# A change to a kernel

A Trainium2 kernel in raw Bass for eight cores. Each change is traced through the code before it is run; then its result is given, and at the end why.

## The inputs

From the reference program:

~~~python
kernel_name = 'mk_conv_seq_d4_conv_nhwc256_r4_e3513c'
~~~

The reference program's inputs, by name, type and shape, before any split over the cores:

~~~text
x: float32 [8, 56, 56, 64]
L0_conv_w_theta: float32 [64, 32]
L0_conv_b_theta: float32 [32]
L0_conv_w_phi: float32 [64, 32]
L0_conv_b_phi: float32 [32]
L0_conv_w_g: float32 [64, 32]
L0_conv_b_g: float32 [32]
L0_conv_w_out: float32 [32, 64]
L0_conv_b_out: float32 [64]
L1_conv_Wq: float32 [64, 64]
L1_conv_Wk: float32 [64, 64]
L1_conv_Wv1: float32 [64, 64]
L1_conv_Wv2: float32 [64, 64]
L1_conv_Wo: float32 [64, 64]
L1_conv_W1: float32 [64, 128]
L1_conv_b1: float32 [128]
L1_conv_W2: float32 [128, 64]
L1_conv_b2: float32 [64]
L1_conv_g_agg: float32 [64]
L1_conv_be_agg: float32 [64]
L1_conv_g_out: float32 [64]
L1_conv_be_out: float32 [64]
L2_conv_wqkv1: float32 [384, 64]
L2_conv_a1: float32 [1, 16]
L2_conv_g1: float32 [64]
L2_conv_b1: float32 [64]
L2_conv_wqkv2: float32 [384, 64]
L2_conv_a2: float32 [1, 16]
L2_conv_g2: float32 [64]
L2_conv_b2: float32 [64]
L2_conv_wqkv3: float32 [384, 64]
L2_conv_a3: float32 [1, 16]
L2_conv_g3: float32 [64]
L2_conv_b3: float32 [64]
L2_conv_wqkv4: float32 [384, 64]
L2_conv_a4: float32 [1, 16]
L2_conv_g4: float32 [64]
L2_conv_b4: float32 [64]
L2_conv_proj_w: float32 [64, 320]
L2_conv_proj_b: float32 [64]
L2_conv_gp: float32 [64]
L2_conv_bp: float32 [64]
L2_conv_edge_skel: int32 [2, 49]
L2_conv_edge_cay: int32 [2, 120]
L3_conv_w1: float32 [2, 8, 8, 8]
L3_conv_b1: float32 [2, 8, 8]
L3_conv_w2: float32 [2, 8, 8, 8]
L3_conv_b2: float32 [2, 8, 8]
~~~

## The kernel

This version passes the check below. Parts that the changes do not touch are left out, as marked.

~~~python
from contextlib import ExitStack
import numpy as np
import concourse.bass as bass
from concourse import mybir
F32 = mybir.dt.float32
BF16 = mybir.dt.bfloat16
ALU = mybir.AluOpType
ACT = mybir.ActivationFunctionType
AX = mybir.AxisListType
CORES = 8
B, H, W, C = 1, 56, 56, 64
N = H * W
P = 128
def on_chip(nc, ctx, signals, stage):
    def buffer(name, shape, dt=F32):
        return ctx.enter_context(nc.sbuf_tensor(f"{stage}_{name}", shape, dt))
    def semaphore(name):
        return signals.enter_context(nc.semaphore(f"{stage}_{name}"))
    return buffer, semaphore, ctx.enter_context(nc.psum_tensor(f"{stage}_banks", [P, 8, 512], F32))
def shifted(ap, offset, dims):
    return bass.AP(ap.tensor, ap.offset + offset, [list(ap.ap[0])] + [list(d) for d in dims])
# ... lines 22 to 26 left out
def load_rows(queue, dst, x, first, rest):
    ROW, NT = 64, H // 2
# ... lines 29 to 35 left out
def nonlocal_stage(nc, signals, x, w_theta, b_theta, w_phi, b_phi, w_g, b_g, w_out, b_out, identity, ident, tokens, later):
    D = w_theta.shape[1]
    A = D + 1
    TT = 2 * W
    NT = N // TT
    ROW = 64
    NQ = 8 * W
    QC = N // NQ
    PER = NQ // TT
    KT = [P] * (N // P) + [N % P]
    NK = len(KT)
    PAIRS = (NK + 1) // 2
    UNITS = QC * PAIRS
# ... lines 49 to 59 left out
        first = c * PAIRS
# ... lines 61 to 75 left out
    BANK = [n % 8 if n < len(early) else SIDE_BANKS[(n - len(early)) % 3] for n in range(len(JOBS))]
# ... lines 77 to 82 left out
    with ExitStack() as ctx:
        sb, sem, ps = on_chip(nc, ctx, signals, "nl")
        ident_b = sb("ident_b", [P, P], BF16)
        w4 = [sb("w_theta4", [C + 1, 4, D]), sb("w_phi4", [C + 1, 4, D])]
        wg, wo = sb("wg", [C + 1, A]), sb("wo", [64 + A, C + 1])
# ... lines 88 to 109 left out
        CLEARED = 5
# ... lines 111 to 117 left out
        def _(pe):
# ... lines 119 to 123 left out
            def side_job(n):
                what, m = JOBS[n]
                bank = ps[:, BANK[n], :]
# ... lines 127 to 212 left out
            at = len(early)
# ... lines 214 to 227 left out
        def _(act):
            act.dma_start(ident[:, :], identity).then_inc(ident_in, 16)
            for t, w, v in ((w4[THETA], w_theta, b_theta), (w4[PHI], w_phi, b_phi)):
                act.dma_start(t[0:C, :, :], w.unsqueeze(1).broadcast_to([C, 4, D])).then_inc(w_in, 16)
                act.dma_start(t[C:C + 1, :, :], v.unsqueeze(0).unsqueeze(0).broadcast_to([1, 4, D])).then_inc(w_in, 16)
            act.wait_ge(cleared, 2)
            act.dma_start(wg[0:C, 0:D], w_g).then_inc(wg_in, 16)
            act.dma_start(wg[C:C + 1, 0:D], b_g.unsqueeze(0)).then_inc(wg_in, 16)
            for r in (0, 64):
                act.dma_start(wo[r:r + D, 0:C], w_out).then_inc(wo_in, 16)
                act.dma_start(wo[r + D:r + A, 0:C], b_out.unsqueeze(0)).then_inc(wo_in, 16)
            act.preload_act_table_set("natural_log_exp_and_others")
            def side_job(n):
                what, m = JOBS[n]
                bank = ps[:, BANK[n], :]
                if what in "TPGR":
                    act.wait_ge(side_mm, n + 1)
                if what == "T":
                    act.activation(xT[0:C, m * NQ:(m + 1) * NQ].rearrange("p (r w) -> p r w", w=W),
                                   bank[0:C, :].rearrange("p (r w) -> p r w", w=ROW)[:, :, 0:W], ACT.Copy).then_inc(act_out, 1)
                if what == "P":
                    which, c = m
                    act.activation(projected[which][:, c * NQ:(c + 1) * NQ], bank[:, 0:NQ], ACT.Copy).then_inc(act_out, 1)
                if what == "R":
                    act.activation(less[:, m * NQ:(m + 1) * NQ], bank[0:LESS, 0:NQ], ACT.Copy).then_inc(act_out, 1)
                if what == "G" and m == 0:
                    act.activation(g[:, 0:G, :], bank[:, 0:G * A].rearrange("p (m a) -> p m a", a=A), ACT.Copy).then_inc(act_out, 1)
                if what == "G" and m == 1:
                    act.activation(g[:, G:NK - 1, :], bank[:, 0:(NK - 1 - G) * A].rearrange("p (m a) -> p m a", a=A), ACT.Copy)
                    act.activation(g[0:KT[-1], NK - 1, :], bank[0:KT[-1], (NK - 1 - G) * A:(NK - G) * A], ACT.Copy).then_inc(act_out, 1)
            for n in range(len(early)):
                side_job(n)
            at = len(early)
            for n in range(UNITS + 1):
                if n < UNITS:
                    c, u = n // PAIRS, n % PAIRS
                    for m in pair(u):
# ... lines 265 to 268 left out
                        act.activation(probs[0:KT[m], i % 4, :], ps[0:KT[m], S_BANKS[i % 3], 0:NQ], ACT.Exp).then_inc(probs_ready, 1)
# ... lines 270 to 277 left out
        def _(dve):
            dve.memset(warm[:, :], 0.0).then_inc(warm_ready, 1)
            dve.memset(wg[:, :], 0.0).then_inc(cleared, 1)
            dve.memset(wo[:, :], 0.0).then_inc(cleared, 1)
# ... lines 282 to 285 left out
            dve.memset(wg[C:C + 1, D:A], 1.0).then_inc(made, 1)
            dve.memset(wo[D:A, C:C + 1], 1.0).then_inc(made, 1)
            dve.memset(wo[64 + D:64 + A, C:C + 1], 1.0).then_inc(made, 1)
            dve.wait_ge(ident_in, 16)
            dve.tensor_copy(ident_b[:, :], ident[:, :]).then_inc(ident_b_made, 1)
# ... lines 291 to 301 left out
            def maxima(c):
# ... lines 303 to 305 left out
                for n in range(PIECES):
                    dve.wait_ge(nmax_step, c * STEPS + 2 * n + 1)
                    ins = dve.tensor_copy(nmax_cols[:, :, :, n], rest.unsqueeze(2).broadcast_to([TT, PER, 2]))
                    if n == PIECES - 1:
                        ins.then_inc(nmax_ready, 1)
                        break
                    ins.then_inc(nmax_step, 1)
                    dve.wait_ge(nmax_step, c * STEPS + 2 * n + 2)
                    dve.tensor_tensor(left[:, n, :], rest, nmax_cols[:, :, 0, n], ALU.subtract).then_inc(nmax_step, 1)
                    rest = left[:, n, :]
            def sums_out(c):
                dve.wait_ge(pv_done, (c + 1) * PAIRS)
                for r in (0, 64):
                    ins = dve.tensor_copy(y[r:r + A, c % 2, :, 0:W], ps[r:r + A, 6 + c % 2, 0:NQ].rearrange("p (r w) -> p r w", w=W))
                ins.then_inc(y_ready, 1)
            def tokens_out(c, n):
# ... lines 322 to 326 left out
                dve.tensor_tensor(o[:, ts, :], pt[:, :, 0:C], rec[:, ts].unsqueeze(2).broadcast_to([P, PER, C]), ALU.mult).then_inc(dve_out, 1)
                dve.wait_ge(dve_out, emptied(n)[1])
                dve.tensor_tensor(o[:, ts, :], o[:, ts, :], x_in[:, ts, :], ALU.add).then_inc(out_ready, 1)
            for n in range(len(early)):
                side_job(n)
            at = len(early)
# ... lines 333 to 345 left out
def triangle_stage(nc, signals, tokens, turned_or_nodes, k):
    HEADS, DK = 8, 8
    HH = HEADS // 2
    ROW = 64
    TT = 2 * ROW
    NT = H // 2
    CH = 8 * W
    NC = N // CH
    JP = 64
    PAD = JP * W
    GR = 4
    IIS = H // GR
    UI = 8
    NU = H // UI
    WB = 3
    SC = IIS * W
# ... lines 362 to 378 stand in the diff
    HALVES = [slice(0, T2), slice(T2, NT)]
    GT = T2 // 2
# ... lines 381 to 387 stand in the diff
        third = turned_or_nodes
        xT = third[:, :]
        S = sb("S", [P, HH, JP, W])
        mx = sb("mx", [P, 2, 2, HW])
# ... lines 392 to 398 stand in the diff
        v1p, v2s = sb("v1p", [P, H, HH * DK]), sb("v2s", [P, HH, DK, W])
        stat = sb("stat", [P, 4, NT])
        km = area[:, 0:HH * N].rearrange("p (h n) -> p h n", h=HH)
# ... lines 402 to 412 stand in the diff
        behind = S[:, :, :, :].rearrange("p a j l -> p (a j l)")
        hid = behind[:, 0:NT * TT]
        t0, t1, h1, h2 = (behind[:, NT * TT + n * NT * C:NT * TT + (n + 1) * NT * C].rearrange("p (t c) -> p t c", c=C) for n in range(4))
        X = third.rearrange("p (k n t c) -> p k n t c", k=2, n=2, c=C)[:, :, 0]
        pads_cleared, v1s_cleared, woz_made = sem("pads_cleared"), sem("v1s_cleared"), sem("woz_made")
        prep_mm, prep_act, prep_dve, x_twice = sem("prep_mm"), sem("prep_act"), sem("prep_dve"), sem("x_twice")
        max_mm, max_out, max_step, less_ready = sem("max_mm"), sem("max_out"), sem("max_step"), sem("less_ready")
# ... lines 420 to 426 stand in the diff
            "h_ready", "hT_mm", "hT_out", "hid_mm", "hid_out", "f_mm", "out_ready"))
        block = ctx.enter_context(nc.Block())
        PADS = 2
        PREP = [("T", c) for c in range(NC)]
        for c in range(NC):
# ... lines 432 to 442 left out
        ALL_V = sum(PREP_BY[w](c) == "act" for w, c in PREP)
        def turned_by(p, tl):
            return "dve" if p == 0 and tl % 2 else "act"
        t_by = {"act": t_act, "dve": t_dve}
        def taken_turns(p, tl, e):
# ... lines 448 to 455 stand in the diff
            return e, p * OWNER.count(e) + OWNER[:u + 1].count(e)
        def buffer_of(p, u):
            e, count = made_units(p, u)
            return wv_[:, (count - 1) % WB, :, :, :] if e == "dve" else pool_wv[:, (count - 1) % POOL_WB, :, :, :]
        def buffer_before(p, u):
            e, count = made_units(p, u)
            depth = WB if e == "dve" else POOL_WB
            return [q * UNITS + v + 1 for q in range(HH) for v in range(UNITS) if made_units(q, v) == (e, count - depth)]
# ... lines 464 to 468 left out
        def _(pe):
# ... lines 470 to 524 left out
            def transposes(p, tls):
                if p == 0:
                    pe.wait_ge(exp_done, GROUPS)
                ring = len(FIRST_T_BANKS) if p == 0 else 2
                for tl in tls:
                    if tl >= ring:
                        e = turned_by(p, tl - ring)
                        pe.wait_ge(t_by[e], taken_turns(p, tl - ring, e))
                    for m in range(TL):
                        mm = pe.transpose(ps[0:JP, t_bank(p, tl), m * P:(m + 1) * P], shifted(S[:, slot(p), 0, :], TL * tl + m, [[W, JP]]), ident[:, :])
                    mm.then_inc(t_mm, 1)
# ... lines 536 to 574 stand in the diff
                hf, gp = n // 2, n % 2
                if n >= 2:
                    pe.wait_ge(wo_out, n - 1)
                for p in range(HH):
                    for m in range(2):
                        mm = pe.matmul(ps[64 * m:64 * m + C, n % 2, 0:HC], woz[:, 2 * gp + m, p, :], A[p][:, hf * HC:(hf + 1) * HC], start=(p == 0), stop=(p == HH - 1))
                mm.then_inc(wo_mm, 1)
            for n in range(4):
                if n % 2 == 0:
                    pe.wait_ge(wo_out, n + 2)
                for t in range(GT * n, GT * n + GT):
                    mm = pe.transpose(ps[0:TT, 2 + n, (t - GT * n) * C:(t - GT * n + 1) * C], yT[0:C, t * TT:(t + 1) * TT], ident[0:C, 0:C])
# ... lines 587 to 596 left out
            def hidden(c):
# ... lines 598 to 601 left out
                pe.matmul(ps[:, 6 + c % 2, 0:(b - a) * TT], w1[:, :], hT[:, a * TT:b * TT], start=True, stop=True).then_inc(hid_mm, 1)
# ... lines 603 to 618 left out
        def keys_queries(engine, e, values_out=None):
            for n, (what, c) in enumerate(PREP[:FIRST_V]):
                pt, cols = ps[:, PREP_BANK[n], :], slice(c * CH, (c + 1) * CH)
                if what == "T" and e == "act":
                    engine.wait_ge(prep_mm, n + 1)
                    engine.activation(xT[0:C, cols].rearrange("p (r w) -> p r w", w=W), pt[0:C, :].rearrange("p (r w) -> p r w", w=ROW)[:, :, 0:W], ACT.Copy).then_inc(prep_act, 1)
# ... lines 625 to 629 left out
                if what in "KQ" and PREP_BY[what](c) == e:
                    engine.wait_ge(prep_mm, n + 1)
                    if what == "K":
                        for m in range(HH):
                            ins = scaled_copy(engine, e, km[:, slot(m), cols], pt[:, 0:CH], smask[:, m:m + 1])
                    else:
                        ins = plain_copy(engine, e, qT[:, cols], pt[:, 0:CH])
                    ins.then_inc(prep_by[e], 1)
        def turns_out(engine, e, p, tl):
            engine.wait_ge(t_mm, p * NTL + tl + 1)
            for s in range(2):
                ins = plain_copy(engine, e, E[64 * s:64 * s + 64, p % 2, :, TL * tl:TL * tl + TL], ps[0:JP, t_bank(p, tl), :].rearrange("p (l s n) -> p s n l", l=TL, s=2)[:, s, 0:H, :])
            ins.then_inc(t_by[e], 1)
        @block.scalar
        def _(act):
            def values_out(n):
                c, pt = PREP[n][1], ps[:, PREP_BANK[n], :]
                act.wait_ge(prep_mm, n + 1)
                for s in range(2):
                    rows, cs = slice(64 * s, 64 * s + 64), slice(HH * DK * s, HH * DK * (s + 1))
                    act.activation(v1p[rows, 8 * c:8 * c + 8, :], pt[0:64, :].rearrange("p (i c) -> p i c", c=C)[:, :, cs], ACT.Copy)
                    ins = act.activation(v2s[rows, :, :, 8 * c:8 * c + 8].rearrange("p h d l -> p (h d) l"), pt[64:128, :].rearrange("p (l c) -> p c l", c=C)[:, cs, :], ACT.Copy)
                ins.then_inc(prep_act, 1)
            keys_queries(act, "act", values_out)
            for c in (3, 4):
                values_out(PREP_AT["V", c])
            for t in range(GROUPS):
                act.wait_ge(less_ready, t + 1)
# ... lines 658 to 703 stand in the diff
                for m in range(2):
                    ins = act.activation(shifted(yT[0:C, :], (2 * gp + m + hf * (IIS // 2) * GR) * ROW, [[GR * ROW, IIS // 2], [1, W]]),
                                         ps[64 * m:64 * m + C, n % 2, 0:HC].rearrange("p (i l) -> p i l", l=W), ACT.Copy)
                ins.then_inc(wo_out, 1)
            def squares(h, n, half_):
                act.wait_ge(centred, 2 * n + half_ + 1)
                act.activation(t1[:, HALVES[half_], :], h[:, HALVES[half_], :], ACT.Square).then_inc(squared, 1)
            def reciprocal_roots(n, half_):
                ts = HALVES[half_]
                act.wait_ge(var_ready, 2 * n + half_ + 1)
                act.activation(stat[:, 3, ts], stat[:, 2, ts], ACT.Ln).then_inc(log_ready, 1)
                act.wait_ge(log_ready, 2 * n + half_ + 1)
                act.activation(stat[:, 3, ts], stat[:, 3, ts], ACT.Exp, scale=-0.5).then_inc(rstd_ready, 1)
# ... lines 717 to 720 left out
            for h_ in range(2):
                cs = range(h_ * FT_HALF, (h_ + 1) * FT_HALF)
                def hidden_out(c):
                    a, b = FT[c]
                    act.wait_ge(hid_mm, c + 1)
                    act.activation(hid[:, a * TT:b * TT], ps[:, 6 + c % 2, 0:(b - a) * TT], ACT.Relu, bias=b1c[:, 0:1]).then_inc(hid_out, 1)
                for c in cs:
                    a, b = FT[c]
                    act.wait_ge(hT_mm, c + 1)
                    act.activation(hT[0:C, a * TT:b * TT], ps[0:C, c % 2, 0:(b - a) * TT], ACT.Copy).then_inc(hT_out, 1)
                    if c > cs[0]:
                        hidden_out(c - 1)
                hidden_out(cs[-1])
            for h_ in range(2):
# ... lines 735 to 741 stand in the diff
            v = values[:, DH * dh:DH * dh + DH, :].unsqueeze(1).broadcast_to([P, UI, DH, W])
            return engine.tensor_tensor(buffer_of(p, u), e, v, ALU.mult)
        @block.gpsimd
        def _(pool):
            pool.memset(qT[:, N:PAD], 0.0).then_inc(pads_cleared, 1)
            pool.memset(S[:, :, H:JP, :], 0.0).then_inc(pads_cleared, 1)
            pool.memset(v1s_[:, 0:DK + V1S], 0.0).then_inc(v1s_cleared, 1)
            pool.wait_ge(s_mm, GROUPS)
            pool.memset(v1s_[:, DK + V1S:], 0.0).then_inc(v1s_cleared, 1)
            pool.wait_ge(prep_act, ALL_V)
            for p in range(HH):
                for e in ("act", "dve"):
                    pool.wait_ge(t_by[e], taken_turns(p, NTL - 1, e))
# ... lines 755 to 757 left out
        def _(dve):
# ... lines 759 to 768 left out
                dve.wait_ge(max_step, 1)
                dve.tensor_tensor(mx[:, 0, 0, :], mx[:, 0, 0, :], mx[:, 0, 1, :], ALU.max).then_inc(max_step, 1)
            def less_maxima():
                dve.wait_ge(max_step, 2)
                for t in range(GROUPS):
                    dve.wait_ge(s_mm, t + 1)
# ... lines 775 to 789 stand in the diff
            for tl in range(NTL):
                if turned_by(0, tl) == "dve":
# ... lines 792 to 811 stand in the diff
                ins.then_inc(ln, 1)
                steps += 1
            def spread(src, dst, half_):
                ts = HALVES[half_]
                dve.wait_ge(ln, steps)
                step(dve.tensor_reduce(stat[:, 0, ts], src[:, ts, :], AX.X, ALU.add))
                dve.wait_ge(ln, steps)
                step(dve.tensor_scalar(stat[:, 1, ts], stat[:, 0, ts], -1.0 / C, None, ALU.mult))
                dve.wait_ge(ln, steps)
                dve.tensor_tensor(dst[:, ts, :], src[:, ts, :], stat[:, 1, ts].unsqueeze(2).broadcast_to([P, T2, C]), ALU.add).then_inc(centred, 1)
            def variance(half_, n):
# ... lines 823 to 826 left out
                dve.tensor_scalar(stat[:, 2, ts], stat[:, 0, ts], 1.0 / C, EPS, ALU.mult, ALU.add).then_inc(var_ready, 1)
# ... lines 828 to 865 left out
            variance(1, 1)
            scaled(h2, X[:, 1], 3, 1, 1).then_inc(out_ready, 1)
def triangle_constants(nc, ctx, signals, a, nodes):
    DK, HH, GR = 8, 4, 4
    SCALE = 1.0 / float(DK) ** 0.5
    buffer = lambda name, shape: ctx.enter_context(nc.sbuf_tensor(f"tri_{name}", shape, F32))
# ... lines 872 to 890 stand in the diff
        for g in range(GR):
            for s in range(2):
                r = 32 * g + DK * s
                plain.append((k["wo"][r:r + DK, :, :], w("Wo")[s * HH * DK:(s + 1) * HH * DK, :].rearrange("(p d) c -> d p c", d=DK)))
        for n_, name in enumerate(("b2", "g_agg", "be_agg", "g_out", "be_out")):
            for r in ((0, P),) if n_ < 3 else ((0, W), (64, W)):
                plain.append((k["rows"][r[0]:r[0] + r[1], n_, :], w(name).unsqueeze(0).broadcast_to([r[1], C])))
        for dst, src in plain:
            queue.dma_start(dst, src).then_inc(loaded, 16)
        assert len(plain) == LOADS
        queue.wait_ge(loaded, 16 * LOADS)
    def clear(pool):
        for n, (dst, value) in enumerate(((k["mask"][:, :], 0.0), (wide[:, :, :], 0.0), (k["rows"][:, :, :], 0.0), (k["wo"][:, :, :], 0.0), (nodes, 0.0))):
            pool.memset(dst, value).then_inc(cleared, 1)
            pool.wait_ge(cleared, n + 1)
    def make(dve):
        dve.memset(k["ones"][:, :], 0.0).then_inc(made, 1)
# ... lines 908 to 911 left out
        dve.wait_ge(loaded, 16 * LOADS)
        dve.tensor_tensor(k["smask"][:, :], k["mask"][:, 0:HH], k["mask"][:, HH:2 * HH], ALU.add).then_inc(made, 1)
        dve.wait_ge(made, 2)
        dve.tensor_scalar(k["smask"][:, :], k["smask"][:, :], SCALE, None, ALU.mult)
    return k, load, clear, make
def graph_stage(nc, signals, nodes, tokens, ident, k_):
    L = 4
    HEADS, DH = 8, 8
# ... lines 920 to 922 left out
    ES = k_["edges"]
    E = [ES[l % 2] for l in range(L)]
# ... lines 925 to 929 left out
    GT = 7
    NG = T2 // GT
    PAIRS = T2 // 2
# ... lines 933 to 955 left out
    with ExitStack() as ctx:
        sb, sem, ps = on_chip(nc, ctx, signals, "gat")
        wqk_, wvp_, wlast, ablk, rows, half, one, gat, scat = (k_[n] for n in ("wqk", "wvp", "wlast", "ablk", "rows", "half", "one", "gather", "scatter"))
# ... lines 959 to 974 left out
        cleared = sem("cleared")
        spare_rows_zero = sem("spare_rows_zero")
        x_new = sem("x_new")
        xg_mm, xg_out, z_mm, az_done, expz_done, lnz_done, z_done, s_mm = (sem(n) for n in ("xg_mm", "xg_out", "z_mm", "az_done", "expz_done", "lnz_done", "z_done", "s_mm"))
        smax_done, s_sub, s_exp = sem("smax_done"), sem("s_sub"), sem("s_exp")
        turn_mm, proj_mm, xT_out, v2_out, acc_done = (sem(n) for n in ("turn_mm", "proj_mm", "xT_out", "v2_out", "acc_done"))
        st_mm, st_out, sig_mm, sig_done, v2g_mm, msg_done, agg_mm, agg_done = (
            sem(n) for n in ("st_mm", "st_out", "sig_mm", "sig_done", "v2g_mm", "msg_done", "agg_mm", "agg_done"))
        ln, root, sq_done, cent, var_ready, rstd_ready, normed, gained = (
            sem(n) for n in ("ln", "root", "sq_done", "cent", "var_ready", "rstd_ready", "normed", "gained"))
# ... lines 985 to 989 left out
        def _(pe):
# ... lines 991 to 1077 left out
            def back(l, k):
# ... lines 1079 to 1095 left out
                def sums(n):
# ... lines 1097 to 1213 left out
        def _(dve):
# ... lines 1215 to 1288 left out
            def newton(k):
# ... lines 1290 to 1305 left out
            def back(l, k):
# ... lines 1307 to 1320 left out
                def sums_out(gr):
                    dve.wait_ge(agg_mm, lk * 2 * NG + 2 * gr + 2)
                    r = rs[:, GT * HEADS * gr:GT * HEADS * (gr + 1)].unsqueeze(2).broadcast_to([P, GT * HEADS, DH])
                    ins = dve.tensor_tensor(y[:, GT * gr:GT * gr + GT, :].rearrange("p t (h d) -> p (t h) d", d=DH),
# ... lines 1325 to 1369 left out
def graph_constants(nc, ctx, signals, a):
    L, BETA, J = 4, 0.8, W + 7
    T2 = H // 4
    edges = (a["L2_conv_edge_skel"], a["L2_conv_edge_cay"])
    ES = [e.shape[1] for e in edges]
    buffer = lambda name, shape, dt=F32: ctx.enter_context(nc.sbuf_tensor(f"gat_{name}", shape, dt))
    sem = lambda name: signals.enter_context(nc.semaphore(f"gat_{name}"))
# ... lines 1377 to 1380 left out
    CLEARED, LOADS = 10, 2 * L + 3 + 4 + 5 + 2 + 4
    def later(ctx):
        buffer = lambda name, shape, dt=F32: ctx.enter_context(nc.sbuf_tensor(f"gat_{name}", shape, dt))
# ... lines 1384 to 1387 left out
        def load(queue):
            queue.wait_ge(cleared, CLEARED)
            plain = [(k["wvp"][t * C:(t + 1) * C, :, t, :], a["graph_wvp"][0:L].rearrange("l c n -> c l n")) for t in range(2)]
# ... lines 1391 to 1434 left out
KW, KH = W // 2 + 1, H // 2 + 1
DFT_PARTS = [("w_real", KW), ("w_imag", KW), ("h_real", KH), ("h_imag", KH), ("back_h_real", H), ("back_h_imag", H), ("back_w", 64)]
def fourier_constants(nc, ctx, signals, a):
    D = 2 * C
    buffer = lambda name, shape: ctx.enter_context(nc.sbuf_tensor(f"fft_{name}", shape, F32))
    sem = lambda name: signals.enter_context(nc.semaphore(f"fft_{name}"))
    k = {"tab": buffer("tab", [P, sum(n for _, n in DFT_PARTS)]), "w": [buffer("w1", [P, D]), buffer("w2", [P, D])], "b": [buffer("b1", [P, 1]), buffer("b2", [P, 1])]}
    loaded, cleared = sem("loaded"), sem("rows_cleared")
    LOADS = 5
# ... lines 1444 to 1457 left out
def fourier_stage(nc, signals, x, ident, k, out):
    LAMBDA = 0.01
    T, ROW = 32, 64
# ... lines 1461 to 1464 left out
    BANKS = 8
    GT = 7
# ... lines 1467 to 1479 left out
    with ExitStack() as ctx:
        sb, sem, ps = on_chip(nc, ctx, signals, "fft")
        Z = sb("Z", [P, C, KW])
        S = sb("S", [P, KW, KH])
# ... lines 1484 to 1490 left out
        out_by = {e: sem(f"{e}_out") for e in ("act", "dve")}
# ... lines 1492 to 1504 left out
        def _(pe):
            def bank(name, j):
# ... lines 1507 to 1515 left out
            for j in range(4):
                at = bank("along_w", j)
                for m in range(16):
                    for u in range(2):
                        rows = slice(ROW * u, ROW * u + W)
# ... lines 1521 to 1524 left out
            for j in range(2):
                at = bank("along_h", j)
# ... lines 1527 to 1536 left out
            for j in range(4):
                at = bank("turn", j)
# ... lines 1539 to 1544 left out
            for j in range(8):
                at = bank("back_h", j)
# ... lines 1547 to 1551 left out
            for j in range(LAST):
                at = bank("back_w", j)
# ... lines 1554 to 1557 left out
        def copies(engine, e, copy):
            for name, j in [(name, j) for name, count in STAGE for j in range(count)]:
# ... lines 1560 to 1563 left out
                at = ps[:, job % BANKS, :]
# ... lines 1565 to 1577 left out
                if name == "dense1":
                    engine.activation(S1[:, cols], at[:, 0:HALF[j]], ACT.Relu, bias=bd[0][:, 0:1]).then_inc(out_by[e], 1)
                if name == "dense2":
                    v = S2[:, :, :].rearrange("p a b -> p (a b)")[:, cols]
                    c = clip[:, j, 0:HALF[j]]
                    engine.tensor_scalar(v, at[:, 0:HALF[j]], bd[1][:, 0:1], None, ALU.add).then_inc(out_by[e], 1)
                    engine.wait_ge(out_by[e], copied(e, job + 1))
                    engine.tensor_scalar(c, v, LAMBDA, -LAMBDA, ALU.min, ALU.max).then_inc(clipped, 1)
                    engine.wait_ge(clipped, j + 1)
                    engine.tensor_tensor(v, v, c, ALU.subtract).then_inc(shrunk, 1)
                if name == "back_w":
                    ts = slice(GT * j, GT * j + GT)
                    engine.tensor_tensor(Y[:, ts, :].rearrange("p t c -> p c t"), at[:, 0:C * GT].rearrange("p (c t) -> p c t", t=GT),
                                         x[:, ts, :].rearrange("p t c -> p c t"), ALU.add).then_inc(out_by[e], 1)
        @block.scalar
        def _(act):
            copies(act, "act", lambda to, src: act.activation(to, src, ACT.Copy).then_inc(out_by["act"], 1))
        @block.vector
        def _(dve):
            copies(dve, "dve", lambda to, src: dve.tensor_copy(to, src).then_inc(out_by["dve"], 1))
# ... lines 1598 to 1602 left out
def dft_tables():
# ... lines 1604 to 1615 left out
    both = np.where((kw == 0) | (kw == W // 2), 1.0, 2.0)[:, None]
# ... lines 1617 to 1619 left out
    at = 0
    for name, n in DFT_PARTS:
        for first, parts in ((0, upper), (64, lower)):
# ... lines 1623 to 1626 left out
def conv_sequence(nc, a, out):
    with ExitStack() as signals, ExitStack() as ctx:
        buffer = lambda name, shape: ctx.enter_context(nc.sbuf_tensor(name, shape, F32))
        ident = buffer("ident", [P, P])
# ... lines 1631 to 1635 left out
        rows = tokens[:, 0:H // 2, :]
# ... lines 1637 to 1649 left out
def laid_out(inputs):
# ... lines 1651 to 1653 left out
    for l in range(4):
# ... lines 1655 to 1658 left out
        acols.append(np.tile(a.pop(f"L2_conv_a{l + 1}")[0], 8))
    wvp.append(np.concatenate([proj[:, 4 * C:].T, np.zeros((C, 2 * C), np.float32)], 1))
    a["graph_wqk"], a["graph_wvp"], a["graph_a"] = np.stack(wqk), np.stack(wvp), np.stack(acols, 1)
    for n in (1, 2):
        w = a.pop(f"L3_conv_w{n}")
        m = np.zeros((2, 8, 8, 2, 8, 8), np.float32)
        for k in range(8):
            for r in range(2):
                for s in range(2):
                    m[r, k, :, s, k, :] = w[(r + s) % 2, k]
        a[f"fourier_w{n}"], a[f"fourier_b{n}"] = m.reshape(2 * C, 2 * C), a.pop(f"L3_conv_b{n}").reshape(2 * C, 1)
    a["dft"] = dft_tables()
    a["identity"] = np.eye(P, dtype=np.float32)
# ... lines 1672 to 1677 stand in the diff
    import concourse.bacc as _bacc
    from concourse.bass_utils import run_bass_kernel_spmd as _run
    nc = _bacc.Bacc("TRN2", target_bir_lowering=False, num_devices=1)
    x = np.ascontiguousarray(inputs["x"])
    arrays, args = {}, {}
    for name, v in laid_out(inputs).items():
        v = np.ascontiguousarray(v[0:1] if name == "x" else v)
        arrays[f"in_{name}_dram"] = v
        args[name] = nc.dram_tensor(f"in_{name}_dram", v.shape, mybir.dt.from_np(v.dtype), kind="ExternalInput").ap()
    out = nc.dram_tensor("out_0_dram", (B, H, W, C), F32, kind="ExternalOutput").ap()
    conv_sequence(nc, args, out)
    r = _run(nc, [{**arrays, "in_x_dram": x[core:core + 1]} for core in range(CORES)], core_ids=list(range(CORES)))
    return np.concatenate([r.results[core]["out_0_dram"] for core in range(CORES)], axis=0)
~~~

## The check

Each version is built for the chip and then run in the instruction-level simulator with its race detector on. The run must end, and the outputs must be finite and agree with the reference within bounds. A version can fail by a data race, a semaphore race, a deadlock, NaN or inf, wrong values, a read of memory that it has not written, or a refusal by the build. The simulator fills memory that was never written with NaN and refuses most reads of bytes that still belong to an earlier tile. The race detector takes semaphore waits and drains, with what follows from them, as order. Queue order serves between TensorE's matmuls and transposes, except in the row-tile case below; on another engine it does not order a compute instruction's write after an earlier compute instruction's read, whatever the distance. It also counts as data races, when nothing orders them, two engines on one PSUM bank and 32-partition quadrant, reads included; two matmuls from different row tiles of one tiling mode into one bank and quadrant; and two Pool instructions in which different Q7 cores both read or both write the same 16 partitions, the cores being counted from each operand's start partition. A wait on an engine's compute instruction covers its earlier compute instructions. Most reads of SBUF or PSUM bytes last written under another tensor's name are refused, padding included.

## Change 1, to the kernel above

~~~diff
--- before.py
+++ after.py
@@ -362,17 +362,22 @@
     HC = SC // 2
     HW = HH * W
     UNITS = 2 * NU
-    POOL_UNITS, POOL_WB = (2, 5, 9, 12), 2
+    POOL_UNITS, POOL_WB = (2, 4, 7, 9, 12), 2
     OWNER = ["pool" if u in POOL_UNITS else "dve" for u in range(UNITS)]
-    NEWTON_AT = 7
+    FI = (8, IIS - 8)
+    FIRST_II = (0, FI[0])
+    FC = [slice(0, FI[0] * W), slice(FI[0] * W, SC)]
+    LAST_UNIT = (2 * FI[0] // 2, UNITS)
+    NEWTON_AT, SUMS_AT, HEADS_AT = (5, 10), (None, 6), (11, 1)
+    DP = DK // 2
     DH = DK // 2
     PITCH = 2 * DK
     TL = 4
     NTL = W // TL
     TURNS = [[], [0], [1], [2, 3], [4, 5]] + [[tl] for tl in range(6, NTL)] + [[]]
-    SUM_BANK, V2_BANK = 5, 7
+    OUT_BANK, SUM_BANK, V2_BANK = 2, 6, 7
     V_BANKS, S_BANKS = (0, 1, 6, 7), (2, 3, 4, 5)
-    FIRST_T_BANKS = (0, 1, 4, 5)
+    FIRST_T_BANKS = (0, 1, 2, 3)
     GROUPS = H // 4
     EPS = 1e-5
     T2 = NT // 2
@@ -381,7 +386,8 @@
     FT = [(t, min(t + 4, h.stop)) for h in HALVES for t in range(h.start, h.stop, 4)]
     FT_HALF = len(FT) // 2
     K_BY = ["dve" if c % 2 == 0 else "act" for c in range(NC)]
-    ident, smask, wk, wq, wv, wo, w1, w2, b1c, rows, ones = (k[n] for n in ("ident", "smask", "wk", "wq", "wv", "wo", "w1", "w2", "b1c", "rows", "ones"))
+    ident, smask, wk, wq, wv, wo, w1, w2, b1c, rows, ones, evenodd = (k[n] for n in (
+        "ident", "smask", "wk", "wq", "wv", "wo", "w1", "w2", "b1c", "rows", "ones", "evenodd"))
     with ExitStack() as ctx:
         sb, sem, ps = on_chip(nc, ctx, signals, "tri")
         x_t = tokens
@@ -392,7 +398,7 @@
         TURNED, WV = N, UI * DH * W
         area = sb("area", [P, max(2 * TURNED + WB * WV, HH * N)])
         E = area[:, 0:2 * TURNED].rearrange("p (b i l) -> p b i l", b=2, l=W)
-        V1S = H * DH * PITCH
+        V1S = H * DP * PITCH
         v1s_ = sb("v1s", [P, DK + 2 * V1S])
         v1s = [v1s_[:, DK + b * V1S:DK + (b + 1) * V1S] for b in range(2)]
         qT = v1s_[:, DK + V1S:DK + V1S + PAD]
@@ -402,11 +408,12 @@
         wv_ = area[:, 2 * TURNED:2 * TURNED + WB * WV].rearrange("p (b i d l) -> p b i d l", b=WB, i=UI, d=DH)
         pool_wv = third.rearrange("p (b i d l) -> p b i d l", b=POOL_WB, i=UI, d=DH)
         v2_near = ps[:, V2_BANK, 0:DK * W].rearrange("p (d l) -> p d l", l=W)
-        sums = ps[:, SUM_BANK:SUM_BANK + 2, 0:HC]
+        sums = [ps[:, SUM_BANK, 0:FI[f] * W] for f in range(2)]
+        out_by = [ps[:, OUT_BANK + 2 * f:OUT_BANK + 2 * f + 2, 0:FI[f] // 2 * 2 * W].rearrange("p b (i e l) -> p b i e l", e=2, l=W) for f in range(2)]
         slot = lambda p: HH - 1 - p
         A = [S[:, slot(p), 0:IIS, :].rearrange("p j l -> p (j l)") for p in range(HH)]
-        rsum = [S[:, slot(p), IIS:2 * IIS, :].rearrange("p j l -> p (j l)").rearrange("p (f n) -> p f n", f=2) for p in range(HH)]
-        guess = [S[:, slot(p), 2 * IIS:3 * IIS, :].rearrange("p j l -> p (j l)").rearrange("p (f n) -> p f n", f=2) for p in range(HH)]
+        rsum = [S[:, slot(p), IIS:2 * IIS, :].rearrange("p j l -> p (j l)") for p in range(HH)]
+        guess = [S[:, slot(p), 2 * IIS:3 * IIS, :].rearrange("p j l -> p (j l)") for p in range(HH)]
         woz = v1p[:, :, :].rearrange("p i c -> p (i c)")[:, 0:GR * HH * C].rearrange("p (g h c) -> p g h c", g=GR, h=HH)
         yT = area[:, 0:H * ROW]
         hT = third
@@ -420,7 +427,7 @@
         s_mm, exp_done = sem("s_mm"), sem("exp_done")
         t_mm, t_act, t_dve, v1s_done = sem("t_mm"), sem("t_act"), sem("t_dve"), sem("v1s_done")
         dve_unit, pool_unit, used, v2_ready = sem("dve_unit"), sem("pool_unit"), sem("used"), sem("v2_ready")
-        sum_mm, log_done, guessed, newton, rsum_done, half_done = (sem(n) for n in ("sum_mm", "log_done", "guessed", "newton", "rsum_done", "half_done"))
+        sum_mm, log_done, guessed, newton, rsum_done, odd_done, joined, half_done = (sem(n) for n in ("sum_mm", "log_done", "guessed", "newton", "rsum_done", "odd_done", "joined", "half_done"))
         wo_mm, wo_out, y_mm, ln = sem("wo_mm"), sem("wo_out"), sem("y_mm"), sem("ln")
         centred, squared, var_ready, log_ready, rstd_ready = (sem(n) for n in ("centred", "squared", "var_ready", "log_ready", "rstd_ready"))
         h_ready, hT_mm, hT_out, hid_mm, hid_out, f_mm, out_ready = (sem(n) for n in (
@@ -448,8 +455,11 @@
             return sum(turned_by(q, t) == e for q in range(p + 1) for t in range(NTL if q < p else tl + 1))
         def t_bank(p, tl):
             return FIRST_T_BANKS[tl % 4] if p == 0 else tl % 2
-        def out_bank(p, f):
-            return 2 + (2 * p + f) % 3
+        def out_at(ii):
+            f = int(ii >= FI[0])
+            per = FI[f] // 2
+            n = ii - FIRST_II[f]
+            return OUT_BANK + 2 * f + n // per, n % per, per
         unit_by = {"dve": dve_unit, "pool": pool_unit}
         def made_units(p, u):
             e = OWNER[u]
@@ -536,39 +546,38 @@
             def all_turned(p):
                 for e in ("act", "dve"):
                     pe.wait_ge(t_by[e], taken_turns(p, NTL - 1, e))
-            def sums_over_j(p):
-                if p:
-                    pe.wait_ge(rsum_done, p)
-                for hf in range(2):
-                    for g in range(GR):
-                        mm = pe.matmul(ps[32 * g:32 * g + 32, SUM_BANK + hf, 0:HC], ones[:, :], shifted(E[:, p % 2, 0, :], (hf * (IIS // 2) * GR + g) * W, [[GR * W, IIS // 2], [1, W]]), start=True, stop=True)
+            def sums_over_j(p, f):
+                if 2 * p + f:
+                    pe.wait_ge(rsum_done, 2 * p + f)
+                for g in range(GR):
+                    mm = pe.matmul(ps[32 * g:32 * g + 32, SUM_BANK, 0:FI[f] * W], ones[:, :], shifted(E[:, p % 2, 0, :], (FIRST_II[f] * GR + g) * W, [[GR * W, FI[f]], [1, W]]), start=True, stop=True)
                 mm.then_inc(sum_mm, 1)
             emptied(len(PREP) - 1)
             transposes(0, range(NTL))
             for p in range(HH):
                 all_turned(p)
-                sums_over_j(p)
-                if p >= 2:
-                    pe.wait_ge(half_done, 2 * (p - 2) + 2)
+                sums_over_j(p, 0)
+                pe.wait_ge(v1s_done, p + 1)
                 for u in range(UNITS):
-                    dh, ub = u // NU, u % NU
-                    if ub == 0:
-                        pe.wait_ge(v1s_done, 2 * p + dh + 1)
-                    if p and dh == 0 and 2 * ub + 1 == 7:
-                        pe.wait_ge(half_done, 2 * (p - 1) + 1)
+                    ub, dh = u // 2, u % 2
+                    if p and u in (0, LAST_UNIT[0]):
+                        pe.wait_ge(half_done, 2 * (p - 1) + (1 if u == 0 else 2))
                     if p + 1 < HH:
                         transposes(p + 1, TURNS[u])
                     e, count = made_units(p, u)
                     pe.wait_ge(unit_by[e], count)
                     products = buffer_of(p, u)
                     for r in range(2):
-                        ii = 2 * ub + r
-                        for d in range(DH):
+                        bank, n, per = out_at(2 * ub + r)
+                        for dp in range(DH // 2):
                             for g in range(GR):
-                                at = DK + dh * V1S + ((GR * ii + g) * DH + d) * PITCH - (DH * dh + d)
-                                mm = pe.matmul(ps[32 * g:32 * g + 2 * DK, out_bank(p, ii // 7), (ii % 7) * W:(ii % 7 + 1) * W],
-                                               v1s_[:, at:at + 2 * DK], products[:, GR * r + g, d, :], start=(dh == 0 and ii % 7 == 0 and d == 0), stop=(dh == 1 and ii % 7 == 6 and d == DH - 1))
+                                d2 = dh * (DH // 2) + dp
+                                at = DK + p % 2 * V1S + ((GR * (2 * ub + r) + g) * DP + d2) * PITCH - 2 * d2
+                                mm = pe.matmul(ps[32 * g:32 * g + 2 * DK, bank, n * 2 * W:(n + 1) * 2 * W],
+                                               v1s_[:, at:at + 2 * DK], products[:, GR * r + g, 2 * dp:2 * dp + 2, :], start=(n == 0 and d2 == 0), stop=(n == per - 1 and d2 == DP - 1))
                     mm.then_inc(used, 1)
+                    if u == SUMS_AT[1]:
+                        sums_over_j(p, 1)
             pe.wait_ge(half_done, 2 * HH)
             pe.wait_ge(woz_made, 1 + GR)
             for n in range(4):
@@ -658,46 +667,57 @@
                 act.activation(S[:, :, 4 * t:4 * t + 4, :], S[:, :, 4 * t:4 * t + 4, :], ACT.Exp).then_inc(exp_done, 1)
                 if ("exp", t) in BESIDE:
                     values_out(PREP_AT["V", BESIDE["exp", t]])
-            def values_spread(p, dh):
-                if p:
-                    act.wait_ge(used, (p - 1) * UNITS + (dh + 1) * NU)
+            def values_spread(p):
+                if p >= 2:
+                    act.wait_ge(used, (p - 1) * UNITS)
                 else:
-                    act.wait_ge(v1s_cleared, dh + 1)
+                    act.wait_ge(v1s_cleared, p + 1)
                 for s in range(2):
                     rows = slice(64 * s, 64 * s + 64)
-                    ins = act.activation(shifted(v1s[dh][rows, :], s * DK, [[DH * PITCH, H], [PITCH, DH]]), v1p[rows, :, p * DK + DH * dh:p * DK + DH * dh + DH], ACT.Copy)
+                    ins = act.activation(shifted(v1s[p % 2][rows, :], s * DK, [[DP * PITCH, H], [PITCH, DP], [1, 2]]), v1p[rows, :, p * DK:p * DK + DK].rearrange("p i (d e) -> p i d e", e=2), ACT.Copy)
                 ins.then_inc(v1s_done, 1)
             def values_near(p):
                 if p:
                     act.wait_ge(dve_unit, p * OWNER.count("dve"))
                 act.activation(v2_near, v2s[:, p, :, :], ACT.Copy).then_inc(v2_ready, 1)
-            def first_guess(p):
-                act.wait_ge(sum_mm, p + 1)
-                act.activation(guess[p], sums, ACT.Ln).then_inc(log_done, 1)
-                act.wait_ge(log_done, p + 1)
-                act.activation(guess[p], guess[p], ACT.Exp, scale=-1.0).then_inc(guessed, 1)
-            def turns(p):
-                for tl in range(NTL):
+            def first_guess(p, f):
+                act.wait_ge(sum_mm, 2 * p + f + 1)
+                act.activation(guess[p][:, FC[f]], sums[f], ACT.Ln).then_inc(log_done, 1)
+                act.wait_ge(log_done, 2 * p + f + 1)
+                act.activation(guess[p][:, FC[f]], guess[p][:, FC[f]], ACT.Exp, scale=-1.0).then_inc(guessed, 1)
+            def odd_only(p, f):
+                act.wait_ge(used, p * UNITS + LAST_UNIT[f])
+                odd = out_by[f][:, :, :, 1, :]
+                act.activation(odd, odd, ACT.Copy, scale=evenodd[:, 1:2]).then_inc(odd_done, 1)
+            def turns(p, tls):
+                if p == HH:
+                    return
+                for tl in tls:
                     if turned_by(p, tl) == "act":
                         turns_out(act, "act", p, tl)
             def zeros_round_wo():
-                act.wait_ge(v1s_done, 2 * HH)
+                act.wait_ge(v1s_done, HH)
                 act.activation(woz.rearrange("p g h c -> p (g h c)").rearrange("p (n q) -> p n q", q=P), ident[:, :].unsqueeze(1).broadcast_to([P, GR * HH * C // P, P]), ACT.Copy, scale=0.0).then_inc(woz_made, 1)
                 act.wait_ge(woz_made, 1)
                 for g in range(GR):
                     act.activation(woz[32 * g:32 * g + 32, g, :, :], wo[32 * g:32 * g + 32, :, :], ACT.Copy).then_inc(woz_made, 1)
-            turns(0)
+            turns(0, range(NTL))
             values_near(0)
-            values_spread(0, 0)
+            values_spread(0)
             for p in range(HH):
-                if p:
-                    values_spread(p, 0)
-                    values_near(p)
-                first_guess(p)
-                values_spread(p, 1)
+                first_guess(p, 0)
                 if p + 1 < HH:
-                    turns(p + 1)
-            zeros_round_wo()
+                    values_spread(p + 1)
+                else:
+                    zeros_round_wo()
+                turns(p + 1, range(0, 8))
+                first_guess(p, 1)
+                turns(p + 1, range(8, 11))
+                odd_only(p, 0)
+                turns(p + 1, range(11, NTL))
+                if p + 1 < HH:
+                    values_near(p + 1)
+                odd_only(p, 1)
             for n in range(4):
                 hf, gp = n // 2, n % 2
                 act.wait_ge(wo_mm, n + 1)
@@ -735,7 +755,7 @@
                 squares(h2, 1, h_)
                 reciprocal_roots(1, h_)
         def weighted(engine, p, u, values):
-            dh, ub = u // NU, u % NU
+            ub, dh = u // 2, u % 2
             for at in buffer_before(p, u):
                 engine.wait_ge(used, at)
             e = E[:, p % 2, UI * ub:UI * ub + UI, :].unsqueeze(2).broadcast_to([P, UI, DH, W])
@@ -775,15 +795,21 @@
                     to = S[:, :, 4 * t:4 * t + 4, :].rearrange("p h (b j) l -> p b j h l", b=2)
                     most = mx[:, 0, 0, :].rearrange("p (h l) -> p h l", h=HH).unsqueeze(1).unsqueeze(1).broadcast_to([P, 2, 2, HH, W])
                     dve.tensor_tensor(to, group(t).rearrange("p b j (h l) -> p b j h l", h=HH), most, ALU.subtract).then_inc(less_ready, 1)
-            def reciprocals(p):
-                dve.wait_ge(guessed, p + 1)
-                dve.tensor_tensor(sums, sums, guess[p], ALU.mult).then_inc(newton, 1)
-                dve.wait_ge(newton, p + 1)
-                dve.scalar_tensor_tensor(rsum[p], sums, 2.0, guess[p], ALU.subtract, ALU.mult).then_inc(rsum_done, 1)
+            def reciprocals(p, f):
+                n = 2 * p + f + 1
+                dve.wait_ge(guessed, n)
+                dve.tensor_tensor(sums[f], sums[f], guess[p][:, FC[f]], ALU.mult).then_inc(newton, 1)
+                dve.wait_ge(newton, n)
+                dve.scalar_tensor_tensor(rsum[p][:, FC[f]], sums[f], 2.0, guess[p][:, FC[f]], ALU.subtract, ALU.mult).then_inc(rsum_done, 1)
             def heads_out(p, f):
-                dve.wait_ge(rsum_done, p + 1)
-                dve.wait_ge(used, p * UNITS + (UNITS if f else NU + 4))
-                dve.scalar_tensor_tensor(A[p][:, f * HC:(f + 1) * HC], ps[:, out_bank(p, f), 0:HC], -1.0, rsum[p][:, f, :], ALU.mult, ALU.mult).then_inc(half_done, 1)
+                n = 2 * p + f + 1
+                even, odd = out_by[f][:, :, :, 0, :], out_by[f][:, :, :, 1, :]
+                dve.wait_ge(odd_done, n)
+                dve.scalar_tensor_tensor(even, even, evenodd[:, 0:1], odd, ALU.mult, ALU.add).then_inc(joined, 1)
+                dve.wait_ge(joined, n)
+                dve.wait_ge(rsum_done, n)
+                of = lambda t: t[p][:, FC[f]].rearrange("p (b i l) -> p b i l", b=2, l=W)
+                dve.scalar_tensor_tensor(of(A), even, -1.0, of(rsum), ALU.mult, ALU.mult).then_inc(half_done, 1)
             keys_queries(dve, "dve")
             maxima()
             less_maxima()
@@ -792,20 +818,20 @@
                     turns_out(dve, "dve", 0, tl)
             dve.wait_ge(prep_act, ALL_V)
             for p in range(HH):
-                if p:
-                    heads_out(p - 1, 0)
                 for e in ("act", "dve"):
                     dve.wait_ge(t_by[e], taken_turns(p, NTL - 1, e))
                 dve.wait_ge(v2_ready, p + 1)
                 for u in range(UNITS):
                     if OWNER[u] == "dve":
                         weighted(dve, p, u, v2_near).then_inc(dve_unit, 1)
-                    if u == 0 and p:
+                    if u == HEADS_AT[1] and p:
                         heads_out(p - 1, 1)
-                    if u == NEWTON_AT:
-                        reciprocals(p)
-            for f in range(2):
-                heads_out(HH - 1, f)
+                    for f in range(2):
+                        if u == NEWTON_AT[f]:
+                            reciprocals(p, f)
+                    if u == HEADS_AT[0]:
+                        heads_out(p, 0)
+            heads_out(HH - 1, 1)
             steps = 0
             def step(ins):
                 nonlocal steps
@@ -872,19 +898,19 @@
     sem = lambda name: signals.enter_context(nc.semaphore(f"tri_{name}"))
     k = {"mask": buffer("mask", [P, 2 * HH]), "smask": buffer("smask", [P, HH]),
          "wo": buffer("wo", [P, HH, C]), "w2": buffer("w2", [2 * C, C]), "b1c": buffer("b1c", [P, 1]),
-         "rows": buffer("rows", [P, 5, C]), "ones": buffer("ones", [P, 32])}
+         "rows": buffer("rows", [P, 5, C]), "ones": buffer("ones", [P, 32]), "evenodd": buffer("evenodd", [P, 2])}
     wide = buffer("wide", [P, 4, 2 * C])
     for n, name in enumerate(("wk", "wq", "wv", "w1")):
         k[name] = wide[:, n, :]
     loaded, cleared, made = sem("loaded"), sem("cleared"), sem("made")
     w = lambda name: a["L1_conv_" + name]
     CLEARED = 5
-    LOADS = 5 + 6 + 2 * GR + 3 + 2 * 2
+    LOADS = 6 + 6 + 2 * GR + 3 + 2 * 2
     def load(queue):
         n = 0
         queue.wait_ge(cleared, CLEARED)
         plain = [(k["mask"][r:r + C, :], a["head_mask"]) for r in (0, C)]
-        plain += [(k["w1"][0:C, :], w("W1")), (k["w2"][:, :], w("W2")), (k["b1c"][:, :], w("b1").unsqueeze(1))]
+        plain += [(k["evenodd"][:, :], a["even_odd"]), (k["w1"][0:C, :], w("W1")), (k["w2"][:, :], w("W2")), (k["b1c"][:, :], w("b1").unsqueeze(1))]
         for n in range(2):
             plain += [(k["wk"][0:C, n * C:(n + 1) * C], w("Wk")), (k["wq"][C:2 * C, n * C:(n + 1) * C], w("Wq"))]
             plain.append((k["wv"][n * C:(n + 1) * C, 0:C], w(("Wv1", "Wv2")[n])))
@@ -1672,6 +1698,7 @@
     a["row_of"] = (np.arange(P) % 64).astype(np.float32)[:, None]
     a["iota_row"] = np.tile(np.arange(64, dtype=np.float32), (P, 1))
     a["head_mask"] = np.kron(np.eye(8, dtype=np.float32), np.ones((8, 1), np.float32))
+    a["even_odd"] = np.tile(np.eye(2, dtype=np.float32), (P // 2, 1))
     a["head_mask16"] = np.kron(np.eye(8, 32, dtype=np.float32), np.ones((16, 1), np.float32))
     return a
 def kernel(**inputs):
~~~

### Trace

1. Diff inventory, in order.
   - Constants: five Pool units (2,4,7,9,12), `FI=(8,6)`, `FC=[0:448],[448:784]`, `LAST_UNIT=(8,14)`, new `NEWTON_AT`, `SUMS_AT`, `HEADS_AT`, `DP=4`. `SUM_BANK` becomes 6, `OUT_BANK` 2, first turn banks 0-3.
   - New constant `evenodd`. `V1S` uses `DP`. `sums[f]` is in bank 6. `out_by[0]` is banks 2,3 and `out_by[1]` is banks 4,5.
   - New semaphores `odd_done` and `joined`; `out_at` replaces `out_bank`.
   - PE: sums in two parts, one `v1s_done` per pass, matmuls over pairs of d with N=112.
   - ACT: `values_spread(p)`, `first_guess(p, f)`, `odd_only`, turns in three ranges, `zeros_round_wo` earlier.
   - DVE/Pool: `ub, dh = u // 2, u % 2`; split `reciprocals`; a two-step `heads_out`.
   - Loads: `LOADS` +1, and the `even_odd` array.

2. Is the `evenodd` load complete and counted? The list now has mask 2, then evenodd, W1, W2 and b1, which is 6, matching `6 + 6 + 2 * GR + 3 + 2 * 2`. The source is `np.tile(eye(2), (64, 1))`, so [128, 2] fp32, and the DMA fills the whole buffer. No clear is needed. `queue.wait_ge(loaded, 16 * LOADS)` covers it.

3. Is the stationary window right? Spread entries lie at `s*8 + e` inside each 16-wide pitch (positions 0,1,8,9). A window starts at -2*d2, so -6 at lowest. The previous pitch's nearest entry is at -7, outside. The window's columns s*8+2*d2+e hold the values. For i=0, d2=3, buffer 0 starts at 8-6=2, inside the cleared pad. Buffer 1 reaches back to positions 10-15 of buffer 0's last pitch; the spread never writes past position 9, so an ACT write of buffer 0 does not meet this read.

4. Output layout. The moving operand is [128, 2, 56] and the output [16, 112]. Row (s, d=2*d2+e) is right only in block e: even partitions need the even block and odd partitions the odd block. `odd_only` scales the odd block by `evenodd[:, 1:2]`, and the join computes even*`evenodd[:, 0:1]` + odd. Mathematically this is the wanted result.

5. PSUM flags. ii=0 is bank 2 n=0, ii=4 bank 3 n=0, ii=8 bank 4 n=0, ii=11 bank 5 n=0. Start is set at n=0, d2=0 for each of four quadrants, the first matmul there in the pass. Later columns find clear bits and overwrite, then accumulate. The largest column end is 448. In unit 10, ii=10 goes to bank 4 and ii=11 starts bank 5. This closes. Partitions 16-31 of each quadrant hold old score data in columns 0:448, which stays finite.

6. Bank reuse. Pass p unit 0 waits for `half_done` 2p-1, unit 8 for 2p. `half_done` follows `joined`, which follows `odd_done`, so both ACT and DVE are off the banks. `odd_only(p, 0)` waits for used 14p+8, the count of unit 7, while PE then writes banks 4,5. First-pass turns in banks 2,3 are closed by `all_turned(0)`. Bank 6: the second sum waits for `rsum_done` 2p+1 and the next pass for 2p+2, after both the ACT and DVE reads.

7. Can it deadlock? For p=0: PE sums f=0, ACT guesses, DVE computes units 0,1,3,5 and then `reciprocals(0,0)`; PE issues sums f=1 after unit 6 with `rsum_done` 1. ACT turns 0-7 need PE only through unit 6. `first_guess(0,1)` needs `sum_mm` 2. Turn 10 is issued at unit 9; its ring wait is for turn 8, which ACT takes after that guess. DVE unit 11 needs `odd_done` 1, which follows turns 8-10. Turn 13 at unit 12 waits for turn 11, after `odd_only(0,0)`. `values_near(1)` waits for 9 DVE units, then `odd_only(0,1)` for used 14. DVE pass 1 starts on `v2_ready` 2, and unit 1's `heads_out(0,1)` needs `odd_done` 2. PE unit 8 of pass 1 needs `half_done` 2, from there. For p=3, `turns(4, ...)` returns at once and `heads_out(3,1)` ends the chain. No cycle.

8. The spread buffers. `values_spread(p+1)` waits for used 14p when p>=1, so pass p-1 has left that buffer; for p+1=1 it waits for `v1s_cleared` 2, behind `s_mm`. There are four increments in all, and `zeros_round_wo` waits for `v1s_done` 4 before replacing v1p. E's old buffer is also free: the first transpose of pass p+1 comes after all of PE's pass p-1 work and its waits on the products.

9. Operand rules for the new instructions. `odd_only` is an ACT copy, PSUM to PSUM in fp32, with a [P,1] scale and three free dims (b 512, i 112, l 1). That is legal. The last instruction of `heads_out` takes `even` from PSUM and `of(rsum)` from SBUF, also legal.

10. What of the join? `dve.scalar_tensor_tensor(even, even, evenodd[:, 0:1], odd, ALU.mult, ALU.add)`. Both `even` and `odd` are slices of `out_by[f]`, a view of `ps`. So in0 and in1 are both PSUM tensors. The page "PSUM — Partial Sum Buffer" of the Trainium skill allows a VectorE instruction at most one PSUM tensor input; with two, the second is read as zeros and no error is raised. The pointer scalar is not counted, but `odd` is a full tensor. No printed line copies `odd` to SBUF: `odd_only` writes it back in place. Other printed VectorE calls (`sums[f]` with `guess`, `v2_near` with E, fourier `at` with x) pair one PSUM input with SBUF.

11. The consequence. With `odd` as zeros, every odd partition of A would be 0, losing half the head channels: finite but wrong. If the builder enforces the limit, the instruction is refused before that, at the first `heads_out(0, 0)`. Whether the check lies in the builder is not visible in the printed lines.

12. Weighing. Sync, banks, flags, windows and load counts all close. The single fault is certain on every schedule: two PSUM tensor inputs in one VectorE instruction. A refusal by the build comes first if the rule is enforced; wrong values come second, if the simulator models the zeros. A simulator that reads both operands faithfully would let it pass. The forecast is a refusal by the build.

Verdict before the run: the build refuses it (chance of passing: 20 in 100).

### Result

The version was refused by the build.

~~~text
AssertionError: scalar_tensor_tensor: in0 and in1 cannot both be in PSUM; an instruction reads at most one non-scalar input from PSUM (copy one to SBUF first)
  line 1673, in conv_sequence: triangle_stage(nc, signals, rows, nodes[:, :], {**tri, "ident": ident})
  line 777, in triangle_stage: @block.vector
  line 833, in _: heads_out(p, 0)
  line 808, in heads_out: dve.scalar_tensor_tensor(even, even, evenodd[:, 0:1], odd, ALU.mult, ALU.add).then_inc(joined, 1)
~~~

## Trying a fix

Step 10 already found this fault. The message's line 808 is the join in `heads_out`: in0 `even` and in1 `odd` both slice `out_by[f]`, a view of `ps`. Line 833 is its first call, `heads_out(p, 0)`. One repair is to give the join its odd block from SBUF. `odd_only` can write it there directly, into rows `3 * IIS:4 * IIS` of the turned slot of `S`.

~~~diff
--- before.py
+++ after.py
@@ -415,4 +415,5 @@
         rsum = [S[:, slot(p), IIS:2 * IIS, :].rearrange("p j l -> p (j l)") for p in range(HH)]
         guess = [S[:, slot(p), 2 * IIS:3 * IIS, :].rearrange("p j l -> p (j l)") for p in range(HH)]
+        odd_part = [S[:, slot(p), 3 * IIS:4 * IIS, :].rearrange("p j l -> p (j l)") for p in range(HH)]
         woz = v1p[:, :, :].rearrange("p i c -> p (i c)")[:, 0:GR * HH * C].rearrange("p (g h c) -> p g h c", g=GR, h=HH)
         yT = area[:, 0:H * ROW]
@@ -688,6 +689,6 @@
             def odd_only(p, f):
                 act.wait_ge(used, p * UNITS + LAST_UNIT[f])
-                odd = out_by[f][:, :, :, 1, :]
-                act.activation(odd, odd, ACT.Copy, scale=evenodd[:, 1:2]).then_inc(odd_done, 1)
+                kept = odd_part[p][:, FC[f]].rearrange("p (b i l) -> p b i l", b=2, l=W)
+                act.activation(kept, out_by[f][:, :, :, 1, :], ACT.Copy, scale=evenodd[:, 1:2]).then_inc(odd_done, 1)
             def turns(p, tls):
                 if p == HH:
@@ -804,10 +805,10 @@
             def heads_out(p, f):
                 n = 2 * p + f + 1
-                even, odd = out_by[f][:, :, :, 0, :], out_by[f][:, :, :, 1, :]
+                of = lambda t: t[p][:, FC[f]].rearrange("p (b i l) -> p b i l", b=2, l=W)
+                even, odd = out_by[f][:, :, :, 0, :], of(odd_part)
                 dve.wait_ge(odd_done, n)
                 dve.scalar_tensor_tensor(even, even, evenodd[:, 0:1], odd, ALU.mult, ALU.add).then_inc(joined, 1)
                 dve.wait_ge(joined, n)
                 dve.wait_ge(rsum_done, n)
-                of = lambda t: t[p][:, FC[f]].rearrange("p (b i l) -> p b i l", b=2, l=W)
                 dve.scalar_tensor_tensor(of(A), even, -1.0, of(rsum), ALU.mult, ALU.mult).then_inc(half_done, 1)
             keys_queries(dve, "dve")
~~~

The join now has one PSUM tensor input. Both blocks hold 448 or 336 elements per partition, as `FC[f]` does. Rows 42 to 55 of the slot lie past `guess` and before the pads at 56; the `used` wait in `odd_only` follows pass p's transposes, their last readers. No semaphore count or allocation changes. The remaining risk is a fault that the refusal hid, in a left-out line or in the new schedule; the traced waits close, so passing is likelier. Chance of passing: 80 in 100.

The patched version was refused by the build.

~~~text
AssertionError: scalar_tensor_tensor: in0 lowers to [[4096, 128], [512, 2], [112, 4], [1, 56]], which has 3 free dimensions of more than one element; the compiler back end takes at most two besides the partition dimension (contiguous dimensions merge: slice or rearrange the operand so that they do, or issue one scalar_tensor_tensor per outer index) (the compiler back end: "ScalarTensorTensor instruction requires 2D or 3D inputs")
  line 1674, in conv_sequence: triangle_stage(nc, signals, rows, nodes[:, :], {**tri, "ident": ident})
  line 778, in triangle_stage: @block.vector
  line 834, in _: heads_out(p, 0)
  line 810, in heads_out: dve.scalar_tensor_tensor(even, even, evenodd[:, 0:1], odd, ALU.mult, ALU.add).then_inc(joined, 1)
~~~

### A second try, on top of the first

The first fault is gone: the message now names only in0 of line 810 and its dimensions, a second limit that the PSUM refusal hid. `even` is [512, 2], [112, 4], [1, 56] per partition. Four blocks at step 112 end at 448, short of the bank step 512, and 56 is short of 112, so nothing merges and three free dimensions remain where two are allowed. The change's `out_by[f]`, with both banks and the even/odd blocks in one operand, set this off. The last `scalar_tensor_tensor` of `heads_out` reads the same `even` and would be refused next. One repair is to issue both once per bank `b`, leaving [112, 4 or 3], [1, 56], and count each semaphore only on the second of its pair. The one in `reciprocals` has a contiguous free dimension and can stay.

~~~diff
--- before.py
+++ after.py
@@ -808,8 +808,12 @@
                 even, odd = out_by[f][:, :, :, 0, :], of(odd_part)
                 dve.wait_ge(odd_done, n)
-                dve.scalar_tensor_tensor(even, even, evenodd[:, 0:1], odd, ALU.mult, ALU.add).then_inc(joined, 1)
+                for b in range(2):
+                    ins = dve.scalar_tensor_tensor(even[:, b, :, :], even[:, b, :, :], evenodd[:, 0:1], odd[:, b, :, :], ALU.mult, ALU.add)
+                ins.then_inc(joined, 1)
                 dve.wait_ge(joined, n)
                 dve.wait_ge(rsum_done, n)
-                dve.scalar_tensor_tensor(of(A), even, -1.0, of(rsum), ALU.mult, ALU.mult).then_inc(half_done, 1)
+                for b in range(2):
+                    ins = dve.scalar_tensor_tensor(of(A)[:, b, :, :], even[:, b, :, :], -1.0, of(rsum)[:, b, :, :], ALU.mult, ALU.mult)
+                ins.then_inc(half_done, 1)
             keys_queries(dve, "dve")
             maxima()
~~~

Every operand of the four instructions now has at most two free dimensions and one PSUM input at most. The two of a pair touch different banks and different columns, and the wait on the second covers the first, so `joined` and `half_done` keep their counts. The risk left lies after the build: a race or a value error that two refusals have hidden. The trace closes the waits, which keeps passing the likelier end. Chance of passing: 80 in 100.

The patched version passed the check.

The pass confirms both build refusals are cured. The odd block really moves to SBUF and each bank gets its own instruction, with waits and counts unchanged. Given up: two `scalar_tensor_tensor` calls per `heads_out` become four, and `odd_only` no longer works in place. The calls in `reciprocals` rightly stay. The hunks were not tested singly, and the patched version was not run on a chip.

## Why change 1 failed

Two rules decide the case. A VectorE instruction reads at most one non-scalar input from PSUM; the first message and the Trainium skill's page "PSUM — Partial Sum Buffer" both give it, and pointer scalars are not counted. A `scalar_tensor_tensor` operand takes at most two free dimensions of more than one element after merging; the second message gives that. Before the change `heads_out` met both: it read one contiguous `ps[:, out_bank(p, f), 0:HC]`, with an immediate and `rsum` in SBUF.

On a chip. The build refuses this version, so no program exists and nothing reaches a chip.

The trace in hindsight. The forecast of a refusal was right. Step 10 decided it, and the result settles step 11's doubt whether the builder enforces the limit.

Step 12's "The single fault" is false: the first try showed a second one. Step 9 missed it. It counted three free dimensions for the ACT copy, which the build did not refuse, but called the last instruction of `heads_out` "also legal". That one reads the same `even` in a `scalar_tensor_tensor`, where three are too many.

Step 3 has false offsets. "For i=0, d2=3, buffer 0 starts at 8-6=2" drops `d2 * PITCH`: 8 + 48 - 6 = 50, and the lowest start is 8, at d2 = 0. "Buffer 1 reaches back to positions 10-15 of buffer 0's last pitch" is false too: its lowest start is `DK + V1S`, its own beginning.

Step 5's "old score data" on partitions 16-31 rests on left-out score lines; in banks 2 and 3 the first-pass turns write partitions 0-63 after the scores, so partitions 16-31 and 48-63 there hold turned data instead.

Step 7's "DVE unit 11 needs `odd_done` 1" is inexact: the product of unit 11 is issued first, and only the `heads_out(0, 0)` behind it waits for `odd_done`.

The build stopped first, so no run of the failing version tested steps 3 to 8; the patched version, which keeps that schedule, passed.

To carry over. When a change gives a VectorE instruction two tensor inputs, trace each back to its memory. At most one may be in PSUM, and scaling a block in place there does not move it to SBUF. Then count the free dimensions of more than one element that do not merge: a `scalar_tensor_tensor` operand takes at most two.
